# A change to a kernel

A Trainium2 kernel in raw Bass. Each change is traced through the code before it is run; then its result is given, and at the end why.

## The inputs

From the reference program:

~~~python
kernel_name = 'mk_gnn_resnorm_d1_gnn_r8_ed59f7'
~~~

The reference program's inputs, by name, type and shape:

~~~text
x: float32 [6250, 128]
src: int32 [200000]
dst: int32 [200000]
edge_attr_20: float32 [200000, 20]
edge_weight: float32 [200000]
L0_gnn_W_in2f: float32 [128, 128]
L0_gnn_W_filt1: float32 [20, 128]
L0_gnn_b_filt1: float32 [128]
L0_gnn_W_filt2: float32 [128, 128]
L0_gnn_b_filt2: float32 [128]
L0_gnn_W_out1: float32 [128, 128]
L0_gnn_b_out1: float32 [128]
L0_gnn_W_out2: float32 [128, 128]
L0_gnn_b_out2: float32 [128]
~~~

## The kernel

This version passes the check below. Parts that the changes do not touch are left out, as marked.

~~~python
import math
from contextlib import ExitStack
import concourse.bass as bass
import numpy as np
from concourse import mybir
from concourse.alu_op_type import AluOpType as ALU
P = 128
NODES, DIM, RBF = 6250, 128, 20
EDGES = 200000
TILES = 4
GROUP = TILES * P
GROUPS = -(-EDGES // GROUP)
QUAD = 4
UNIT = 24
ROUTED_AT = (3, 6, 10, 13, 17, 20, 23)
PER_UNIT = len(ROUTED_AT)
# ... lines 17 to 19 left out
UNITS = -(-GROUPS // UNIT)
SLOTS = UNITS * UNIT
# ... lines 22 to 27 left out
HALF = UNIT // 2
ROUTES = PER_UNIT * (UNITS - 1)
TABLES = 4
PER_QUAD = QUAD * TILES
PAIRS = (GROUPS + 1) // 2
STRIPS = 2
STRIP = P // STRIPS
SLOT_TILES = 7
BUCKETS = STRIPS * SLOT_TILES
BUCKET = 448
SLOT_ROWS = SLOT_TILES * P
MOVING = 3 * DIM + 2
RING = SLOT_TILES
ROW = DIM + 1
CHUNK = 4 * P
FULL_CHUNKS = NODES // CHUNK
NODE_ROWS = -(-NODES // P) * P
TABLE_ROWS = NODE_ROWS + P
WINDOW_ROWS = TABLE_ROWS
LAST_H = WINDOW_ROWS - FULL_CHUNKS * CHUNK
# ... lines 48 to 50 left out
ROUND = 1.5 * 2.0 ** 23
BAND = 32
WEIGHT_COL = HALF * TILES
WINDOW_COL = 2 * HALF * TILES
SLOT_COL = WINDOW_COL + HALF
COLS = SLOT_COL + 4 * TILES
# ... lines 57 to 73 stand in the diff
ACT = mybir.ActivationFunctionType
AX_X = mybir.AxisListType.X
# ... lines 76 to 94 left out
def is_at(g, n):
    return isinstance(g[0], int) and g[1] == n
# ... lines 97 to 156 left out
    before = sum(taken((0, n), y) is not None for n in range(m[1]) for y in range(RING))
# ... lines 158 to 164 left out
def chunk_number(c):
    return 2 * c[0] + c[1]
def after_chunk(c):
    return 2 * c[0] + (c[1] + 1)
def landed_chunk(c):
    return 16 * c[0] + 16 * (c[1] // 2 + 1)
# ... lines 171 to 176 left out
def build(nc, t):
    with ExitStack() as ctx:
        def sb(name, shape, dt):
            return ctx.enter_context(nc.sbuf_tensor(name, shape, dt))
        def sem(name):
            return ctx.enter_context(nc.semaphore(name))
# ... lines 183 to 188 left out
        h_parts = dram("h_parts", (WINDOW_ROWS, 3 * DIM), BF16)
# ... lines 190 to 192 left out
        def at(offset, name, shape, dt):
            return nc.alloc_sbuf_tensor_at(name, shape, dt, offset=arena + offset)
# ... lines 195 to 202 left out
        minus_ln2 = sb("minus_ln2", [P, P], F32)
        ones_bias = sb("ones_bias", [P, P], BF16)
        w_in = sb("w_in", [P, DIM], F32)
        w_f1 = sb("w_f1", [P, DIM], F32)
        w_f2 = sb("w_f2", [P, DIM], F32)
        w_o1 = sb("w_o1", [P, DIM], F32)
        w_o2 = sb("w_o2", [P, DIM], F32)
# ... lines 210 to 214 left out
        edge_cols = sb("edge_cols", [P, 2 * UNITS, COLS], F32)
# ... lines 216 to 233 left out
        x_rows_at = -(-nc.sbuf_base // 32) * 32
        sb("x_rows_space", [P, NODE_ROWS // P * DIM + 8], F32)
        x_rows = nc.alloc_sbuf_tensor_at("x_rows", [P, NODE_ROWS // P * DIM], F32, offset=x_rows_at)
        stats = sb("stats", [P, 2, 4, 6], F32)
        mean_var = sb("mean_var", [P, 2, 4, 2], F32)
# ... lines 239 to 245 stand in the diff
        rank_max = sb("rank_max", [P, 1], F32)
        crowded = sb("crowded", [P, 1], F32)
        crowd = sb("crowd", [1, 1], F32)
        local_parts = sb("local_parts", [P, ROUTES, TILES, 2], BF16)
        slot_node = sb("slot_node", [P, RING, SLOT_TILES], F32)
        src_i = at(0, "src_i", [P, SLOTS * TILES], I32)
        weight_c = at(6528, "weight_c", [P, SLOTS * TILES], F32)
        dst_g = at(13056, "dst_g", [QUADS, QUAD, GROUP], I32)
# ... lines 254 to 272 stand in the diff
        moving = at(51296, "moving", [P, TILES, MOVING], BF16)
        message_r = at(54400, "message_r", [P, TILES, DIM], F32)
        rest_r = at(56448, "rest_r", [P, TILES, DIM], F32)
        h_rows = at(0, "h_rows", [P, 2, TILES, 3, DIM], BF16)
        h_sum = at(6144, "h_sum", [P, 2, GROUP], F32)
# ... lines 278 to 285 left out
        zeros = nc.alloc_sbuf_tensor_at("zeros", [P, TABLE_ROWS // (FIFTHS * P) * DIM], F32, offset=x_rows_at)
        pre_psum = ctx.enter_context(nc.psum_tensor("pre_psum", [P, 2, GROUP], F32))
        both_psum = ctx.enter_context(nc.psum_tensor("both_psum", [P, 2, GROUP], F32))
        unit_psum = ctx.enter_context(nc.psum_tensor("unit_psum", [P, 2, GROUP], F32))
        total_psum = ctx.enter_context(nc.psum_tensor("total_psum", [P, 2, GROUP], F32))
# ... lines 291 to 297 stand in the diff
        dve_step = sem("dve_step")
# ... lines 299 to 307 stand in the diff
        dst_i_loaded = [sem(f"dst_i_loaded{b}") for b in range(2)]
        window_loaded = [sem(f"window_loaded{i}") for i in range(QUAD)]
# ... lines 310 to 315 left out
        table_added = [sem(f"table_added{k}") for k in range(TABLES)]
        rows_gathered = [sem(f"rows_gathered{b}") for b in range(2)]
        h_sum_step, pool_turns = sem("h_sum_step"), sem("pool_turns")
        x_rows_loaded = sem("x_rows_loaded")
        parts_loaded = [sem(f"parts_loaded{b}") for b in range(2)]
        e_half, e_agg_t, e_agg_sb = sem("e_half"), sem("e_agg_t"), sem("e_agg_sb")
        e_pre, e_clamp, e_exp, e_ln, e_hidden = (sem(n) for n in ("e_pre", "e_clamp", "e_exp", "e_ln", "e_hidden"))
# ... lines 323 to 329 stand in the diff
        ring_done, node_done, hot_done = sem("ring_done"), sem("node_done"), sem("hot_done")
        taken_done, acc_done = sem("taken_done"), sem("acc_done")
        filter_psum, gather_psum = both_psum[:, 0, :], both_psum[:, 1, :]
        block = ctx.enter_context(nc.Block())
        def run_groups(eng, step):
# ... lines 335 to 339 left out
            for i in range(LAST_UNIT, GROUPS + 4):
                step((0, i))
        def run_units(eng, unit, rest):
            for u in range(-1, PEELED):
                unit((0, u * UNIT))
# ... lines 345 to 357 stand in the diff
            with eng.Fori(0, CHUNK_PAIRS) as j:
                step((j, CHUNK_FILL))
                step((j, CHUNK_FILL + 1))
            for i in range(CHUNK_FILL + 2 * CHUNK_PAIRS, CHUNKS + 3):
                step((0, i))
# ... lines 363 to 368 stand in the diff
                eng.wait_ge(s, through(g0, kind))
        def rows_landed(eng, g, kind):
            g0 = last_before(g, kind, QUAD)
            if g0 is not None:
                for k in range(TABLES):
# ... lines 374 to 399 stand in the diff
                         ).then_inc(spans_stored, 16)
            sp.wait_ge(dst16_made, 1)
            sp.dma_start(dst16.rearrange("(p e) -> p e", p=QUADS), dst_g16[:, :]).then_inc(edges16_stored, 16)
            sp.wait_ge(src16_made, 1)
            sp.dma_start(src16.rearrange("(p e) -> p e", p=QUADS), src_g16[:, :]).then_inc(edges16_stored, 16)
            sp.wait_ge(spans_stored, 32)
            sp.dma_start(base_all[:, :], base_d.partition_broadcast(P)).then_inc(spans_loaded, 16)
            sp.dma_start(spread_row[:, :], spread_d.partition_broadcast(1)).then_inc(spans_loaded, 16)
            def load_features(quad):
                b = quad[1] % 2
                if not isinstance(quad[0], int) or quad[1] >= 2:
                    sp.wait_ge(pre_done, through_pair((quad[0], 2 * quad[1] - 3)))
                sp.dma_start(f_t[:, b, :], t["f_t"][bass.ds(quad_number(quad) * P, P), :]).then_inc(f_loaded[b], 16)
            def load_dst(g):
                i = g[1] % QUAD
                done_with(sp, pick_done, g, every, QUAD)
                sp.dma_start(dst_b[:, i, :], dst16[bass.ds(number(g) * GROUP, GROUP)].partition_broadcast(P)
                             ).then_inc(dst_b_loaded[i], 16)
            def load_src(g, kind):
                i = g[1] % QUAD
                done_with(sp, same_done, g, kind, QUAD)
# ... lines 421 to 441 stand in the diff
                i = g[1] % QUAD
                start = sp.value_load(base_row[0:1, bass.ds(number(g), 1)], min_val=0, max_val=3 * (NODES - 1))
                done_with(sp, gather_done, g, every, QUAD)
                sp.dma_start(window[:, i, :],
                             h_parts.rearrange("n (k d) -> (n k) d", k=3)[bass.ds(start, P), :]
                             ).then_inc(window_loaded[i], 16)
            def load_dst_rows(quad):
                b = quad[1] % 2
                if not isinstance(quad[0], int) or quad[1] >= 2:
                    for k in range(2):
                        sp.wait_ge(rows_gathered[k], 128 * (UNIT // QUAD) * quad[0] + 128 * (quad[1] - 1))
                sp.dma_start(dst_i[:, b, :], t["dst_cols"][:, bass.ds(quad_number(quad) * PER_QUAD, PER_QUAD)]
# ... lines 454 to 460 stand in the diff
                sp.dma_start(x_rows[:, full // P * DIM:NODE_ROWS // P * DIM], t["x"][full:NODE_ROWS, :]
                             ).then_inc(x_rows_loaded, 16)
# ... lines 463 to 470 stand in the diff
                if not isinstance(g[0], int) or g[1] >= QUAD:
                    load_dst(g)
                load_window(g)
                if plain(g[1]) and (not isinstance(g[0], int) or g[1] >= QUAD):
# ... lines 475 to 504 left out
            def load_tables(c):
                b, tiles = c[1] % 2, tiles_of(c)
# ... lines 507 to 517 left out
        def _(pool):
# ... lines 519 to 526 left out
            pool.iota(row_id[:, :], pattern=[[0, 1]], base=0, channel_multiplier=1,
                      allow_small_or_imprecise_dtypes=True).then_inc(consts_made, 1)
            pool.iota(spare_row[:, :], pattern=[[0, 1]], base=NODE_ROWS, channel_multiplier=1,
                      allow_small_or_imprecise_dtypes=True).then_inc(consts_made, 1)
            pool.iota(order_bits[:, :], pattern=[[0, 1]], base=63 + 127, channel_multiplier=-1
                      ).then_inc(consts_made, 1)
            pool.wait_ge(const_step, 2)
            pool.affine_select(out=earlier[:, :], in_=earlier[:, :], compare_op=ALU.is_ge, fill=0.0, base=-1,
                               pattern=[[1, P]], channel_multiplier=-1).then_inc(consts_made, 1)
            pool.affine_select(out=ident[:, :], in_=ident[:, :], compare_op=ALU.not_equal, fill=1.0, base=0,
# ... lines 537 to 546 stand in the diff
            def scatter(g, kind):
# ... lines 548 to 558 stand in the diff
                        pool.sem_inc(pool_turns, 1)
                    pool.indirect_dma_start(tables[table], bass.IndirectOffsetOnAxis(index[:, i, k:k + 1], 0),
                                            total[:, i, k, 0:DIM], None, compute_op=ALU.add
                                            ).then_inc(table_added[table], 16)
            def gather(g):
                i, quad = g[1] % QUAD, (g[0], g[1] // QUAD)
                pool.wait_ge(dst_i_loaded[quad[1] % 2], quad_landed(quad))
                done_with(pool, h_dst_done, g, every, 2)
                pool.sem_inc(pool_turns, 1)
# ... lines 568 to 580 left out
            with pool.If(is_narrow):
                run_groups(pool, step_narrow)
# ... lines 583 to 590 stand in the diff
                if is_chunk(c):
                    b, n = c[1] % 2, tiles_of(c) * DIM
                    pool.wait_ge(parts_loaded[b], 16 * TABLES * c[0] + 16 * TABLES * (c[1] // 2 + 1))
                    previous(pool, e_agg_t, c, after_chunk)
                    pool.tensor_tensor(half_sum[:, b, 0:n], parts[:, b, 0, 0:n], parts[:, b, 1, 0:n],
                                       ALU.add).then_inc(e_half, 1)
            run_last_layers(pool, last_layers)
        @block.scalar
        def _(act):
            for dest, name in ((w_in, "w_in"), (w_f2, "w_f2"), (w_o2, "w_o2")):
                act.dma_start(dest[:, :], t[name]).then_inc(consts_loaded, 16)
            for dest, name in ((b_f2, "b_f2"), (b_o2, "b_o2")):
                act.dma_start(dest[:, :], t[name].partition_broadcast(P)).then_inc(consts_loaded, 16)
# ... lines 604 to 632 stand in the diff
            is_narrow = act.value_load(narrow[0:1, 0:1], min_val=0, max_val=1)
# ... lines 634 to 674 left out
            def weigh_h_dst(g, kind):
# ... lines 676 to 684 left out
                for k in range(TILES):
# ... lines 686 to 688 left out
                    last = act.activation(h_dst[:, b, d], source, ACT.Copy,
# ... lines 690 to 906 left out
            def last_layers(i):
# ... lines 908 to 923 left out
                if is_chunk(c):
                    b, tiles = c[1] % 2, tiles_of(c)
# ... lines 926 to 934 left out
            for b in range(2):
                act.wait_ge(out_stored[b], landed_chunk((0, CHUNKS - 1 - (CHUNKS - 1 - b) % 2)))
        @block.vector
        def _(dve):
            dve.wait_ge(dst_loaded, 16)
            dve.tensor_reduce(dst_low[:, :], dst_g[:, :, :], AX_X, ALU.min).then_inc(spans_made, 1)
            dve.tensor_reduce(dst_high[:, :], dst_g[:, :, :], AX_X, ALU.max).then_inc(dve_step, 1)
            dve.wait_ge(spans_made, 1)
# ... lines 943 to 950 stand in the diff
                                         ).then_inc(order_made, 1)
                dve.wait_ge(order_made, 1)
                order = order_bits[:, 0:1].bitcast(F32)
                dve.tensor_scalar(order_twice[:, :], order, 2.0, None, ALU.mult).then_inc(order_made, 1)
                dve.tensor_copy(message[:, :, :, DIM:ROW].rearrange("p b k a -> p (b k a)"),
                                order.to_broadcast([P, 3 * TILES])).then_inc(order_made, 1)
                dve.tensor_scalar(row_third[:, :], row_id[:, :], 1.0, 1.0 / 3.0, ALU.subtract, ALU.mult
                                  ).then_inc(order_made, 1)
                dve.wait_ge(order_made, 4)
                dve.tensor_scalar(row_up[:, :], row_third[:, :], ROUND, None, ALU.add).then_inc(order_made, 1)
                dve.wait_ge(order_made, 5)
                dve.tensor_scalar(row_node[:, :], row_up[:, :], ROUND, None, ALU.subtract).then_inc(order_made, 1)
            def make_biases():
                dve.wait_ge(consts_loaded, 16 * 8)
                dve.wait_ge(bias_mm, 1)
                dve.tensor_tensor(bias_tmp[:, 0, 0, :], total_psum[:, 0, 0:DIM], b_f2[:, :], ALU.add
                                  ).then_inc(dve_step, 1)
                dve.tensor_tensor(bias_tmp[:, 1, 0, :], total_psum[:, 0, DIM:2 * DIM], b_o2[:, :], ALU.add
                                  ).then_inc(dve_step, 1)
                steps = 6
                for part in range(3):
                    dve.wait_ge(dve_step, steps)
                    dve.tensor_copy(bias_hi[:, :, part, :], bias_tmp[:, :, part, :]).then_inc(dve_step, 1)
                    steps += 1
                    if part < 2:
                        dve.wait_ge(dve_step, steps)
                        dve.tensor_tensor(bias_tmp[:, :, part + 1, :], bias_tmp[:, :, part, :], bias_hi[:, :, part, :],
                                          ALU.subtract).then_inc(dve_step, 1)
                        steps += 1
                dve.memset(bias_f[:, :, :], 0.0).then_inc(dve_step, 1)
                dve.memset(bias_o[:, :, :], 0.0).then_inc(dve_step, 1)
                dve.wait_ge(dve_step, steps + 2)
                for which, dest in enumerate((bias_f, bias_o)):
                    for part in range(3):
                        q = 32 * part
                        dve.tensor_copy(dest[q:q + 1, :, :], bias_hi[q:q + 1, which:which + 1, part, :]
# ... lines 987 to 1041 stand in the diff
                dve.tensor_scalar(edge_cols[:, :, WINDOW_COL:WINDOW_COL + HALF],
                                  base_all[:, :].rearrange("p (h i) -> p h i", i=HALF), row_node[:, 0:1], None, ALU.add
                                  ).then_inc(window_cols_made, 1)
                dve.tensor_scalar(base_row[:, :], base_all[0:1, :], 3.0, None, ALU.mult).then_inc(dve_step, 1)
                dve.tensor_reduce(widest[:, :], spread_row[:, :], AX_X, ALU.max).then_inc(dve_step, 1)
                dve.wait_ge(dve_step, 3)
                dve.wait_ge(crowd_mm, 1)
                dve.tensor_scalar(crowd[:, :], unit_psum[0:1, 0, 0:1], float(EDGES), widest[:, :], ALU.mult, ALU.add
                                  ).then_inc(dve_step, 1)
                dve.wait_ge(dve_step, 4)
# ... lines 1052 to 1074 stand in the diff
                if not exists(g):
                    return
# ... lines 1077 to 1093 left out
            def finish_hidden(pair):
                if not exists_pair(pair):
                    return
                first = pair[1] % 2 * 2
# ... lines 1098 to 1465 left out
            def last_layers(i):
# ... lines 1467 to 1474 left out
                if is_chunk(c):
                    b, tiles = c[1] % 2, tiles_of(c)
                    dve.wait_ge(e_inv, after_chunk(c))
                    previous(dve, out_stored[b], c, landed_chunk)
                    for k in range(tiles):
                        d = slice(k * DIM, (k + 1) * DIM)
                        last = dve.tensor_scalar(out_rows[:, b, d], y_rows[:, b, d], mean_var[:, b, k, 0:1],
# ... lines 1482 to 1484 left out
                if is_chunk(c):
                    b, tiles = c[1] % 2, tiles_of(c)
# ... lines 1487 to 1492 left out
                    for k in range(tiles):
                        last = dve.bn_stats(stats[:, b, k, :], y_rows[:, b, k * DIM:(k + 1) * DIM])
# ... lines 1495 to 1497 left out
                    for k in range(tiles):
                        last = dve.bn_aggr(mean_var[:, b, k, :], stats[:, b, k, :])
                    last.then_inc(e_aggr, 1)
                c = i
                if is_chunk(c):
                    b, n = c[1] % 2, tiles_of(c) * P
                    dve.wait_ge(e_ln, after_chunk(c))
                    dve.scalar_tensor_tensor(hidden[:, b, 0:n], pre_psum[:, b, 0:n], b_o1[:, 0:1], soft[:, b, 0:n],
                                             ALU.add, ALU.max).then_inc(e_hidden, 1)
            dve.wait_ge(x_rows_loaded, 32)
# ... lines 1508 to 1548 stand in the diff
                if not exists_pair(pair):
                    return
                quad = (pair[0], pair[1] // 2)
                pe.wait_ge(f_loaded[quad[1] % 2], quad_landed(quad))
                if not isinstance(pair[0], int) or pair[1] > 0:
                    pe.wait_ge(hidden_done, through_pair((pair[0], pair[1] - 1)))
                for a in range(2):
                    row = (2 * (pair[1] % 2) + a) * BAND
                    last = pe.matmul(pre_psum[:, a, :], w_f1[row:row + BAND, :], f_t[row:row + BAND, quad[1] % 2, :],
                                     start=True, stop=True)
                last.then_inc(pre_done, 1)
            def second_layer(g):
# ... lines 1561 to 1566 left out
                for k in range(TILES):
                    d = slice(k * DIM, (k + 1) * DIM)
                    last = pe.matmul(filter_psum[:, d], hidden[:, g[1] % QUAD, k * P:(k + 1) * P], w_f2[:, :],
                                     start=False, stop=(k == TILES - 1))
                last.then_inc(filter_done, 1)
            def sum_repeated(g, kind):
# ... lines 1573 to 1578 left out
                for k in range(TILES):
                    d = slice(k % 2 * ROW, (k % 2 + 1) * ROW)
                    last = pe.matmul(total_psum[:, k // 2, d], same[:, b, k, :], message[:, b, k, :],
                                     start=True, stop=True)
                last.then_inc(total_mm_done, 1)
            def gather(g):
# ... lines 1585 to 1590 left out
                for k in range(TILES):
                    last = pe.matmul(gather_psum[:, k * DIM:(k + 1) * DIM], pick[:, g[1] % 2, k * P:(k + 1) * P],
                                     window[:, i, :], start=True, stop=True)
                last.then_inc(gather_done, 1)
            def route(m, k):
# ... lines 1596 to 1607 left out
                for tile in range(TILES):
                    last = pe.matmul(unit_psum[:, k % 2, 0:MOVING], route_hot[:, tile, k * P:(k + 1) * P],
                                     moving[:, tile, :], start=(tile == 0), stop=(tile == TILES - 1))
                last.then_inc(route_mm_done, 1)
            def sum_slots(m, x):
# ... lines 1613 to 1615 left out
                first, final = x == first_taken(m), x == last_taken(m)
# ... lines 1617 to 1622 left out
                for part in range(3):
                    for strip in range(STRIPS):
                        rows = slice(strip * STRIP, (strip + 1) * STRIP)
# ... lines 1626 to 1890 left out
~~~

## The check

Each version is built for the chip and then run in the instruction-level simulator with its race detector on. The run must end, and the outputs must be finite and agree with the reference within bounds. A version can fail by a data race, a semaphore race, a deadlock, NaN or inf, wrong values, a read of memory that it has not written, or a refusal by the build. The simulator fills memory that was never written with NaN and refuses most reads of bytes that still belong to an earlier tile. The race detector takes semaphore waits and drains, with what follows from them, as order. Queue order serves between TensorE's matmuls and transposes, except in the row-tile case below; on another engine it does not order a compute instruction's write after an earlier compute instruction's read, whatever the distance. It also counts as data races, when nothing orders them, two engines on one PSUM bank and 32-partition quadrant, reads included; two matmuls from different row tiles of one tiling mode into one bank and quadrant; and two Pool instructions in which different Q7 cores both read or both write the same 16 partitions, the cores being counted from each operand's start partition. A wait on an engine's compute instruction covers its earlier compute instructions. Most reads of SBUF or PSUM bytes last written under another tensor's name are refused, padding included.

## Change 1, to the kernel above

~~~diff
--- before.py
+++ after.py
@@ -57,17 +57,20 @@
 LN2 = math.log(2.0)
 EXP_ARG_MAX = 41.0
 EPS = 1e-5
-META_HOTS, META_STEPS = 20, 49
+H_BUFFERS = 4
+X_PARTS = (0, 4, 8, 13)
+ZEROS_BY_CHUNK = (0, 2, 4, 6, 8, 9, 11, 12, 14, 15, 17, 18, 19, 20)
 CONSTS = 10
 BIAS_ROWS = 96
 CHUNKS = FULL_CHUNKS + 1
 CHUNK_FILL = 4
 CHUNK_PAIRS = (FULL_CHUNKS - 2 - CHUNK_FILL) // 2
 FIFTHS = 5
-ZEROED = 16 * FIFTHS * TABLES
+ZEROED = 16 * FIFTHS
 assert LAST_OUT == P and LAST_H == 2 * P and RBF < BAND and QUAD * BAND == P
-assert TABLE_ROWS % (FIFTHS * P) == 0 and FULL_CHUNKS // 2 - 1 == FIFTHS
+assert TABLE_ROWS % (FIFTHS * P) == 0
 assert BUCKETS * BUCKET == NODE_ROWS > NODES and RING == PER_UNIT == SLOT_TILES and UNIT % 4 == 0 and HALF % 4 == 0
+assert X_PARTS[-1] == CHUNKS == len(ZEROS_BY_CHUNK) - 1 < BUCKETS and ZEROS_BY_CHUNK[-1] >= FIFTHS * TABLES
 assert LAST_UNIT < GROUPS <= LAST_UNIT + 7
 F32, BF16 = mybir.dt.float32, mybir.dt.bfloat16
 I32, U16 = mybir.dt.int32, mybir.dt.uint16
@@ -239,7 +242,10 @@
         ln_var = sb("ln_var", [P, 2, 4], F32)
         inv_dev = sb("inv_dev", [P, 2, 4], F32)
         eps_col = sb("eps_col", [P, 1], F32)
-        acc_t = sb("acc_t", [P, NODE_ROWS], F32)
+        acc_at = -(-nc.sbuf_base // 32) * 32
+        sb("acc_space", [P, WINDOW_ROWS + 8], F32)
+        acc_t = nc.alloc_sbuf_tensor_at("acc_t", [P, NODE_ROWS], F32, offset=acc_at)
+        x_t = nc.alloc_sbuf_tensor_at("x_t", [P, WINDOW_ROWS], F32, offset=acc_at)
         node_iota = sb("node_iota", [P, SLOT_ROWS], U16)
         earlier = sb("earlier", [P, P], BF16)
         ones_col = sb("ones_col", [P, 1], F32)
@@ -254,19 +260,18 @@
         src_g = at(21248, "src_g", [QUADS, QUAD, GROUP], I32)
         dst_g16 = at(29440, "dst_g16", [QUADS, QUAD * GROUP], U16)
         src_g16 = at(33536, "src_g16", [QUADS, QUAD * GROUP], U16)
-        x_t = at(37632, "x_t", [P, 2, CHUNK], F32)
-        h_out = at(41728, "h_out", [P, 2, 4, 3, DIM], BF16)
-        h_rest = at(47872, "h_rest", [P, 2, 4, DIM], F32)
-        bucket = at(51968, "bucket", [P, ROUTES * TILES], F32)
-        local = at(53760, "local", [P, ROUTES * TILES], F32)
-        src_r = at(55552, "src_r", [P, ROUTES * TILES], I32)
-        in_bucket = at(58496, "in_bucket", [P, BUCKETS, ROUTES * TILES], BF16)
-        rank = at(71040, "rank", [P, ROUTES * TILES], F32)
-        rank_part = at(72832, "rank_part", [P, ROUTES * TILES], F32)
-        bias_tmp = at(74880, "bias_tmp", [P, 2, 3, DIM], F32)
-        bias_hi = at(77952, "bias_hi", [P, 2, 3, DIM], BF16)
-        base_all = at(79488, "base_all", [P, SLOTS], F32)
-        spread_row = at(81120, "spread_row", [1, SLOTS], F32)
+        h_out = at(37632, "h_out", [P, H_BUFFERS, 4, 3, DIM], BF16)
+        h_rest = at(49920, "h_rest", [P, 2, 4, DIM], F32)
+        bucket = at(54016, "bucket", [P, ROUTES * TILES], F32)
+        local = at(55808, "local", [P, ROUTES * TILES], F32)
+        src_r = at(57600, "src_r", [P, ROUTES * TILES], I32)
+        in_bucket = at(60544, "in_bucket", [P, BUCKETS, ROUTES * TILES], BF16)
+        rank = at(73088, "rank", [P, ROUTES * TILES], F32)
+        rank_part = at(74880, "rank_part", [P, 2, ROUTES * TILES], F32)
+        bias_tmp = at(78720, "bias_tmp", [P, 2, 3, DIM], F32)
+        bias_hi = at(81792, "bias_hi", [P, 2, 3, DIM], BF16)
+        base_all = at(83328, "base_all", [P, SLOTS], F32)
+        spread_row = at(84960, "spread_row", [1, SLOTS], F32)
         ring = at(0, "ring", [P, RING, SLOT_TILES, MOVING], BF16)
         scat_hot = at(37856, "scat_hot", [P, RING, BUCKET], BF16)
         route_hot = at(44128, "route_hot", [P, TILES, SLOT_ROWS], BF16)
@@ -291,7 +296,7 @@
         dst_loaded, src_loaded = sem("dst_loaded"), sem("src_loaded")
         src_cols_loaded, cols_loaded, consts_loaded = sem("src_cols_loaded"), sem("cols_loaded"), sem("consts_loaded")
         src_routed_loaded = sem("src_routed_loaded")
-        zeros_made, tables_zeroed = sem("zeros_made"), sem("tables_zeroed")
+        zeros_made, tables_zeroed = sem("zeros_made"), [sem(f"table_zeroed{k}") for k in range(TABLES)]
         const_step, consts_made = sem("const_step"), sem("consts_made")
         dst16_made, src16_made, edges16_stored = sem("dst16_made"), sem("src16_made"), sem("edges16_stored")
         spans_made, spans_stored, spans_loaded = sem("spans_made"), sem("spans_stored"), sem("spans_loaded")
@@ -299,9 +304,9 @@
         cols_made, window_cols_made, flag_made = sem("cols_made"), sem("window_cols_made"), sem("flag_made")
         order_made = sem("order_made")
         bias_mm, bias_made = sem("bias_mm"), sem("bias_made")
-        x_t_loaded = [sem(f"x_t_loaded{b}") for b in range(2)]
+        x_t_loaded = sem("x_t_loaded")
         h_mm, h_hi, h_left, h_mid, h_lo = (sem(n) for n in ("h_mm", "h_hi", "h_left", "h_mid", "h_lo"))
-        h_stored = [sem(f"h_stored{b}") for b in range(2)]
+        h_stored = [sem(f"h_stored{b}") for b in range(H_BUFFERS)]
         f_loaded = [sem(f"f_loaded{b}") for b in range(2)]
         dst_b_loaded = [sem(f"dst_b_loaded{i}") for i in range(QUAD)]
         src_b_loaded = [sem(f"src_b_loaded{i}") for i in range(QUAD)]
@@ -323,7 +328,9 @@
         e_out, e_row, e_stats, e_aggr = sem("e_out"), sem("e_row"), sem("e_stats"), sem("e_aggr")
         e_ln_var, e_inv, e_norm = sem("e_ln_var"), sem("e_inv"), sem("e_norm")
         out_stored = [sem(f"out_stored{b}") for b in range(2)]
-        meta_step, meta_mm, crowd_mm = sem("meta_step"), sem("meta_mm"), sem("crowd_mm")
+        bucket_step, bucket_hot, local_step = sem("bucket_step"), sem("bucket_hot"), sem("local_step")
+        count_mm, rank_taken, rank_summed = sem("count_mm"), sem("rank_taken"), sem("rank_summed")
+        slots_step, crowd_made, crowd_mm = sem("slots_step"), sem("crowd_made"), sem("crowd_mm")
         acc_zeroed = sem("acc_zeroed")
         hi_done, rest_done, mid_done, lo_done = (sem(n) for n in ("hi_done", "rest_done", "mid_done", "lo_done"))
         local_done, route_hot_done, route_mm_done = sem("local_done"), sem("route_hot_done"), sem("route_mm_done")
@@ -345,13 +352,9 @@
             with eng.Fori(0, LOOPS) as j:
                 unit((j, PEELED * UNIT))
             rest()
-        def run_chunks(eng, step, last):
-            step((0, 0), CHUNK // P)
-            step((0, 1), CHUNK // P)
-            with eng.Fori(0, FULL_CHUNKS // 2 - 1) as j:
-                step((j, 2), CHUNK // P)
-                step((j, 3), CHUNK // P)
-            step((0, FULL_CHUNKS), last // P)
+        def run_chunks(step):
+            for n in range(CHUNKS):
+                step((0, n), (LAST_H if n == CHUNKS - 1 else CHUNK) // P)
         def run_last_layers(eng, step):
             for i in range(-2, CHUNK_FILL):
                 step((0, i))
@@ -363,6 +366,9 @@
         def previous(eng, s, c, count, n=2):
             if not isinstance(c[0], int) or c[1] >= n:
                 eng.wait_ge(s, count(plus(c, -n)))
+        def h_landed(eng):
+            for b in range(H_BUFFERS):
+                eng.wait_ge(h_stored[b], 16 * len(range(b, CHUNKS, H_BUFFERS)))
         def done_with(eng, s, g, kind=every, n=0):
             g0 = last_before(g, kind, n)
             if g0 is not None:
@@ -374,26 +380,25 @@
                     eng.wait_ge(table_added[k], adds_before(g0, kind, TILES, k))
         @block.sync
         def _(sp):
-            def load_x_t(c, tiles):
-                b, n = c[1] % 2, chunk_number(c)
-                previous(sp, h_mm, c, after_chunk)
-                sp.dma_start(x_t[:, b, 0:tiles * P], t["x_t"][:, bass.ds(n * CHUNK, tiles * P)]
-                             ).then_inc(x_t_loaded[b], 16)
+            def load_x_t(part):
+                rows = slice(X_PARTS[part] * CHUNK, min(X_PARTS[part + 1] * CHUNK, WINDOW_ROWS))
+                sp.dma_start(x_t[:, rows], t["x_t"][:, rows]).then_inc(x_t_loaded, 16)
             def store_h(c, tiles):
-                b, n = c[1] % 2, chunk_number(c)
                 sp.wait_ge(h_lo, after_chunk(c))
-                sp.dma_start(h_parts[bass.ds(n * CHUNK, tiles * P), :].rearrange("(p t) d -> p t d", t=tiles),
-                             h_out[:, b, 0:tiles, :, :].rearrange("p t k d -> p t (k d)")
-                             ).then_inc(h_stored[b], 16)
+                sp.dma_start(h_parts[bass.ds(chunk_number(c) * CHUNK, tiles * P), :]
+                             .rearrange("(p t) d -> p t d", t=tiles),
+                             h_out[:, c[1] % H_BUFFERS, 0:tiles, :, :].rearrange("p t k d -> p t (k d)")
+                             ).then_inc(h_stored[c[1] % H_BUFFERS], 16)
             sp.dma_start(dst_g[:, :, :], t["dst"].rearrange("(p g e) -> p g e", p=QUADS, e=GROUP)
                          ).then_inc(dst_loaded, 16)
+            load_x_t(0)
             sp.dma_start(src_r[:, :], t["src_routed"]).then_inc(src_routed_loaded, 16)
-            sp.dma_start(src_i[:, :], t["src_cols"]).then_inc(src_cols_loaded, 16)
-            load_x_t((0, 0), CHUNK // P)
-            load_x_t((0, 1), CHUNK // P)
-            sp.dma_start(weight_c[:, :], t["weight_cols"]).then_inc(cols_loaded, 16)
             sp.dma_start(src_g[:, :, :], t["src"].rearrange("(p g e) -> p g e", p=QUADS, e=GROUP)
                          ).then_inc(src_loaded, 16)
+            load_x_t(1)
+            load_x_t(2)
+            sp.dma_start(src_i[:, :], t["src_cols"]).then_inc(src_cols_loaded, 16)
+            sp.dma_start(weight_c[:, :], t["weight_cols"]).then_inc(cols_loaded, 16)
             sp.wait_ge(spans_made, 2)
             sp.dma_start(base_d.rearrange("(p g) -> p g", p=QUADS), dst_low[:, :]).then_inc(spans_stored, 16)
             sp.dma_start(spread_d.rearrange("(p g) -> p g", p=QUADS), dst_spread[:, :]
@@ -421,21 +426,19 @@
                 sp.dma_start(src_b[:, i, :, :].rearrange("p k e -> p (k e)"),
                              src16[bass.ds(number(g) * GROUP, GROUP)].partition_broadcast(P)
                              ).then_inc(src_b_loaded[i], 16)
-            for quad in ((0, 0), (0, 1)):
-                load_features(quad)
-            sp.wait_ge(edges16_stored, 32)
-            for i in range(QUAD):
-                load_dst((0, i))
-                if i != QUAD - 1:
-                    load_src((0, i), plain)
-            with sp.Fori(0, FULL_CHUNKS // 2 - 1) as j:
-                for b in range(2):
-                    load_x_t((j, b + 2), CHUNK // P)
-                    store_h((j, b), CHUNK // P)
-            load_x_t((0, FULL_CHUNKS), LAST_H // P)
-            store_h((0, FULL_CHUNKS - 2), CHUNK // P)
-            store_h((0, FULL_CHUNKS - 1), CHUNK // P)
-            store_h((0, FULL_CHUNKS), LAST_H // P)
+            def load_first_edges():
+                for quad in ((0, 0), (0, 1)):
+                    load_features(quad)
+                sp.wait_ge(edges16_stored, 32)
+                for i in range(QUAD):
+                    load_dst((0, i))
+                    if i != QUAD - 1:
+                        load_src((0, i), plain)
+            def store_chunk(c, tiles):
+                store_h(c, tiles)
+                if is_at(c, CHUNKS // 2):
+                    load_first_edges()
+            run_chunks(store_chunk)
             sp.wait_ge(flag_made, 1)
             is_narrow = sp.value_load(narrow[0:1, 0:1], min_val=0, max_val=1)
             def load_window(g):
@@ -454,7 +457,8 @@
                              ).then_inc(dst_i_loaded[b], 16)
             def load_rows_of_x():
                 full = FULL_CHUNKS * CHUNK
-                sp.wait_ge(tables_zeroed, ZEROED)
+                for k in range(TABLES):
+                    sp.wait_ge(tables_zeroed[k], ZEROED)
                 sp.dma_start(x_rows[:, 0:full // P * DIM].rearrange("p (c t d) -> p c t d", t=4, d=DIM),
                              t["x"][0:full, :].rearrange("(c t p) d -> p c t d", p=P, t=4)
                              ).then_inc(x_rows_loaded, 16)
@@ -463,8 +467,7 @@
             def step_narrow(g):
                 g = plus(g, 3)
                 if is_at(g, 1):
-                    for k in range(2):
-                        sp.wait_ge(h_stored[k], 16 * (FULL_CHUNKS // 2 + (k == 0)))
+                    h_landed(sp)
                     load_window((0, 0))
                 if not exists(g) or g[1] < 1:
                     return
@@ -537,10 +540,18 @@
                                pattern=[[-1, P]], channel_multiplier=1).then_inc(consts_made, 1)
             def by_half(x):
                 return x.rearrange("p (h k) -> p h k", k=HALF * TILES)
+            pool.wait_ge(src_loaded, 16)
+            pool.tensor_copy(src_g16[:, :], src_g[:, :, :].rearrange("p g e -> p (g e)")).then_inc(src16_made, 1)
             pool.wait_ge(src_cols_loaded, 16)
             pool.tensor_copy(edge_cols[:, :, 0:WEIGHT_COL], by_half(src_i[:, :])).then_inc(cols_made, 1)
             pool.wait_ge(cols_loaded, 16)
             pool.tensor_copy(edge_cols[:, :, WEIGHT_COL:WINDOW_COL], by_half(weight_c[:, :])).then_inc(cols_made, 1)
+            for b in range(1, BUCKETS):
+                pool.wait_ge(rank_taken, b + 1)
+                if b > 1:
+                    pool.wait_ge(rank_summed, b - 1)
+                pool.tensor_tensor(rank[:, :], rank[:, :], rank_part[:, b % 2, :], ALU.add).then_inc(rank_summed, 1)
+            pool.wait_ge(h_mm, CHUNKS)
             pool.memset(acc_t[:, :], 0.0).then_inc(acc_zeroed, 1)
             pool.wait_ge(flag_made, 1)
             is_narrow = pool.value_load(narrow[0:1, 0:1], min_val=0, max_val=1)
@@ -548,11 +559,12 @@
                 i = g[1] % QUAD
                 pool.wait_ge(total_done, through(g, kind))
                 pool.wait_ge(index_done, through(g, kind))
-                if is_at(g, 0):
-                    pool.wait_ge(tables_zeroed, ZEROED)
                 pool.sem_inc(pool_turns, 1)
                 for k in range(tiles_in(g)):
                     table = table_of(g, kind, k)
+                    if is_at(g, 0):
+                        pool.wait_ge(tables_zeroed[table], ZEROED)
+                        pool.sem_inc(pool_turns, 1)
                     added = adds_before(g, kind, k, table)
                     if not isinstance(g[0], int) or added > 0:
                         pool.wait_ge(table_added[table], added)
@@ -583,8 +595,7 @@
                 pool.wait_ge(route_mm_done, through_tile((0, ROUTES - 1), SLOT_TILES - 1))
             with pool.Else():
                 pool.wait_ge(cols_made, 2)
-                for b in range(2):
-                    pool.wait_ge(h_stored[b], 16 * (FULL_CHUNKS // 2 + (b == 0)))
+                h_landed(pool)
                 run_groups(pool, step_general)
             def last_layers(i):
                 c = plus(i, 1)
@@ -604,29 +615,25 @@
             def zero(k, fifth):
                 rows = bass.ds(fifth * (TABLE_ROWS // FIFTHS), TABLE_ROWS // FIFTHS)
                 act.dma_start(tables[k][rows, :].rearrange("(p r) d -> p (r d)", p=P), zeros[:, :]
-                              ).then_inc(tables_zeroed, 16)
+                              ).then_inc(tables_zeroed[k], 16)
             for dest, name in ((w_f1, "w_f1"), (w_o1, "w_o1")):
                 act.dma_start(dest[:, :], t[name]).then_inc(consts_loaded, 16)
             act.dma_start(b_o1[:, :], t["b_o1"].rearrange("(p a) -> p a", a=1)).then_inc(consts_loaded, 16)
             act.wait_ge(zeros_made, 1)
-            for fifth in range(2):
-                zero(0, fifth)
             act.preload_act_table_set("natural_log_exp_and_others")
             def split_h(c, tiles):
-                b = c[1] % 2
-                if not isinstance(c[0], int):
-                    for k in range(1 + b, TABLES, 2):
-                        zero(k, c[0])
-                else:
-                    zero(0, min(2 + c[1], FIFTHS - 1))
+                b, out = c[1] % 2, c[1] % H_BUFFERS
                 act.wait_ge(h_mm, after_chunk(c))
-                previous(act, h_stored[b], c, landed_chunk)
-                act.activation(h_out[:, b, 0:tiles, 0, :],
+                if c[1] >= H_BUFFERS:
+                    act.wait_ge(h_stored[out], 16 * (c[1] // H_BUFFERS))
+                act.activation(h_out[:, out, 0:tiles, 0, :],
                                pre_psum[:, b, 0:tiles * DIM].rearrange("p (t d) -> p t d", d=DIM), ACT.Copy
                                ).then_inc(h_hi, 1)
+                for n in range(ZEROS_BY_CHUNK[c[1]], min(ZEROS_BY_CHUNK[c[1] + 1], FIFTHS * TABLES)):
+                    zero(n // FIFTHS, n % FIFTHS)
                 act.wait_ge(h_left, after_chunk(c))
-                act.activation(h_out[:, b, 0:tiles, 1, :], h_rest[:, b, 0:tiles, :], ACT.Copy).then_inc(h_mid, 1)
-            run_chunks(act, split_h, LAST_H)
+                act.activation(h_out[:, out, 0:tiles, 1, :], h_rest[:, b, 0:tiles, :], ACT.Copy).then_inc(h_mid, 1)
+            run_chunks(split_h)
             act.wait_ge(consts_loaded, 16 * 8)
             act.wait_ge(consts_made, CONSTS)
             act.wait_ge(flag_made, 1)
@@ -943,8 +950,6 @@
             dve.wait_ge(dve_step, 1)
             dve.tensor_tensor(dst_spread[:, :], dst_high[:, :], dst_low[:, :], ALU.subtract).then_inc(spans_made, 1)
             dve.tensor_copy(dst_g16[:, :], dst_g[:, :, :].rearrange("p g e -> p (g e)")).then_inc(dst16_made, 1)
-            dve.wait_ge(src_loaded, 16)
-            dve.tensor_copy(src_g16[:, :], src_g[:, :, :].rearrange("p g e -> p (g e)")).then_inc(src16_made, 1)
             def make_order():
                 dve.wait_ge(consts_made, CONSTS)
                 dve.tensor_single_scalar(order_bits[:, :], order_bits[:, :], 23, op=ALU.arith_shift_left
@@ -987,55 +992,47 @@
                                         .to_broadcast([1, TILES, DIM])).then_inc(bias_made, 1)
             def place_routed():
                 dve.wait_ge(src_routed_loaded, 16)
-                dve.wait_ge(consts_made, CONSTS)
-                dve.tensor_scalar(rank_part[:, :], src_r[:, :], 0.5 - BUCKET / 2, 1.0 / BUCKET, ALU.add, ALU.mult
-                                  ).then_inc(meta_step, 1)
-                dve.wait_ge(meta_step, 1)
-                dve.tensor_scalar(rank[:, :], rank_part[:, :], ROUND, None, ALU.add).then_inc(meta_step, 1)
-                dve.wait_ge(meta_step, 2)
-                dve.tensor_scalar(bucket[:, :], rank[:, :], ROUND, None, ALU.subtract).then_inc(meta_step, 1)
-                dve.wait_ge(meta_step, 3)
+                dve.tensor_scalar(rank_part[:, 0, :], src_r[:, :], 0.5 - BUCKET / 2, 1.0 / BUCKET, ALU.add, ALU.mult
+                                  ).then_inc(bucket_step, 1)
+                dve.wait_ge(bucket_step, 1)
+                dve.tensor_scalar(rank[:, :], rank_part[:, 0, :], ROUND, None, ALU.add).then_inc(bucket_step, 1)
+                dve.wait_ge(bucket_step, 2)
+                dve.tensor_scalar(bucket[:, :], rank[:, :], ROUND, None, ALU.subtract).then_inc(bucket_step, 1)
+                dve.wait_ge(bucket_step, 3)
                 for b in range(BUCKETS):
                     dve.tensor_scalar(in_bucket[:, b, :], bucket[:, :], float(b), None, ALU.is_equal
-                                      ).then_inc(meta_step, 1)
+                                      ).then_inc(bucket_hot, 1)
                 dve.scalar_tensor_tensor(local[:, :], bucket[:, :], -float(BUCKET), src_r[:, :], ALU.mult, ALU.add
-                                         ).then_inc(meta_step, 1)
-                steps = 3 + BUCKETS + 1
-                dve.wait_ge(meta_step, steps)
+                                         ).then_inc(local_step, 1)
+                dve.wait_ge(local_step, 1)
                 nodes = local[:, :].rearrange("p (g k) -> p g k", k=TILES)
-                dve.tensor_copy(local_parts[:, :, :, 0], nodes).then_inc(meta_step, 1)
-                steps += 1
-                dve.wait_ge(meta_step, steps)
+                dve.tensor_copy(local_parts[:, :, :, 0], nodes).then_inc(local_step, 1)
+                dve.wait_ge(local_step, 2)
                 dve.tensor_tensor(local_parts[:, :, :, 1], nodes, local_parts[:, :, :, 0], ALU.subtract
-                                  ).then_inc(meta_step, 1)
-                steps += 1
-                assert steps == META_HOTS
-                for b in range(BUCKETS):
-                    dve.wait_ge(meta_mm, b + 1)
-                    part = rank if b == 0 else rank_part
-                    dve.wait_ge(meta_step, steps)
-                    dve.tensor_tensor(part[:, :], unit_psum[:, b % 2, 0:ROUTES * TILES], in_bucket[:, b, :], ALU.mult
-                                      ).then_inc(meta_step, 1)
-                    steps += 1
-                    if b:
-                        dve.wait_ge(meta_step, steps)
-                        dve.tensor_tensor(rank[:, :], rank[:, :], rank_part[:, :], ALU.add).then_inc(meta_step, 1)
-                        steps += 1
-                assert steps == META_STEPS - 2
-                dve.wait_ge(meta_step, steps)
+                                  ).then_inc(local_step, 1)
+            def take_ranks(b):
+                dve.wait_ge(count_mm, b + 1)
+                dve.wait_ge(bucket_hot, BUCKETS)
+                if b >= 3:
+                    dve.wait_ge(rank_summed, b - 2)
+                part = rank[:, :] if b == 0 else rank_part[:, b % 2, :]
+                dve.tensor_tensor(part, unit_psum[:, b % 2, 0:ROUTES * TILES], in_bucket[:, b, :], ALU.mult
+                                  ).then_inc(rank_taken, 1)
+            def place_slots():
+                dve.wait_ge(rank_summed, BUCKETS - 1)
+                dve.tensor_reduce(rank_max[:, :], rank[:, :], AX_X, ALU.max).then_inc(crowd_made, 1)
+                dve.wait_ge(crowd_made, 1)
+                dve.tensor_scalar(crowded[:, :], rank_max[:, :], float(STRIP) - 0.5, None, ALU.is_gt
+                                  ).then_inc(crowd_made, 1)
                 places = (bucket[:, :].rearrange("p (u c) -> p u c", c=PER_UNIT * TILES),
                           rank[:, :].rearrange("p (u c) -> p u c", c=PER_UNIT * TILES))
                 slots = edge_cols[:, 0:2 * (UNITS - 1), SLOT_COL:COLS].rearrange("p (u h) c -> p u h c", h=2)
                 n = FIRST_ROUTED * TILES
                 for half, c, d in ((0, slice(0, n), slice(0, n)), (1, slice(n, PER_UNIT * TILES), slice(0, 4 * TILES))):
                     dve.scalar_tensor_tensor(slots[:, :, half, d], places[0][:, :, c], float(STRIP), places[1][:, :, c],
-                                             ALU.mult, ALU.add).then_inc(meta_step, 1)
-                dve.memset(slots[:, :, 0, n:4 * TILES], 0.0).then_inc(meta_step, 1)
-                dve.memset(edge_cols[:, 2 * (UNITS - 1):2 * UNITS, SLOT_COL:COLS], 0.0).then_inc(meta_step, 1)
-                dve.tensor_reduce(rank_max[:, :], rank[:, :], AX_X, ALU.max).then_inc(meta_step, 1)
-                dve.wait_ge(meta_step, steps + 5)
-                dve.tensor_scalar(crowded[:, :], rank_max[:, :], float(STRIP) - 0.5, None, ALU.is_gt
-                                  ).then_inc(meta_step, 1)
+                                             ALU.mult, ALU.add).then_inc(slots_step, 1)
+                dve.memset(slots[:, :, 0, n:4 * TILES], 0.0).then_inc(slots_step, 1)
+                dve.memset(edge_cols[:, 2 * (UNITS - 1):2 * UNITS, SLOT_COL:COLS], 0.0).then_inc(slots_step, 1)
             def judge_windows():
                 dve.wait_ge(spans_loaded, 32)
                 dve.wait_ge(order_made, 6)
@@ -1052,23 +1049,28 @@
                 dve.tensor_scalar(narrow[:, :], crowd[:, :], float(WINDOW_NODES) - 0.5, None, ALU.is_lt
                                   ).then_inc(flag_made, 1)
             def split_h(c, tiles):
-                b = c[1] % 2
+                b, out = c[1] % 2, c[1] % H_BUFFERS
                 dve.wait_ge(h_hi, after_chunk(c))
                 previous(dve, h_mid, c, after_chunk)
+                previous(dve, h_lo, c, after_chunk)
                 dve.tensor_tensor(h_rest[:, b, 0:tiles, :],
                                   pre_psum[:, b, 0:tiles * DIM].rearrange("p (t d) -> p t d", d=DIM),
-                                  h_out[:, b, 0:tiles, 0, :], ALU.subtract).then_inc(h_left, 1)
+                                  h_out[:, out, 0:tiles, 0, :], ALU.subtract).then_inc(h_left, 1)
+                take_ranks(c[1])
                 dve.wait_ge(h_mid, after_chunk(c))
                 dve.wait_ge(h_left, after_chunk(c))
-                dve.tensor_tensor(h_out[:, b, 0:tiles, 2, :], h_rest[:, b, 0:tiles, :], h_out[:, b, 0:tiles, 1, :],
+                dve.tensor_tensor(h_out[:, out, 0:tiles, 2, :], h_rest[:, b, 0:tiles, :], h_out[:, out, 0:tiles, 1, :],
                                   ALU.subtract).then_inc(h_lo, 1)
-                if is_at(c, 0):
-                    make_order()
-                if is_at(c, 1):
-                    place_routed()
-                    judge_windows()
-                    make_biases()
-            run_chunks(dve, split_h, LAST_H)
+            make_order()
+            place_routed()
+            run_chunks(split_h)
+            for b in range(CHUNKS, BUCKETS):
+                take_ranks(b)
+            place_slots()
+            judge_windows()
+            make_biases()
+            dve.wait_ge(slots_step, 4)
+            dve.wait_ge(local_step, 3)
             dve.wait_ge(flag_made, 1)
             is_narrow = dve.value_load(narrow[0:1, 0:1], min_val=0, max_val=1)
             def compare_src(g, kind):
@@ -1508,41 +1510,44 @@
             run_last_layers(dve, last_layers)
         @block.tensor
         def _(pe):
-            pe.wait_ge(consts_loaded, 16 * 8)
-            pe.wait_ge(consts_made, CONSTS)
-            pe.matmul(total_psum[:, 0, 0:DIM], minus_ln2[:, :], w_f2[:, :], start=True, stop=True)
-            pe.matmul(total_psum[:, 0, DIM:2 * DIM], minus_ln2[:, :], w_o2[:, :], start=True, stop=True
-                      ).then_inc(bias_mm, 1)
-            def count_in_buckets():
-                for b in range(BUCKETS):
-                    counts = unit_psum[:, b % 2, 0:ROUTES * TILES].rearrange("p (g k) -> p g k", k=TILES)
-                    here = in_bucket[:, b, :].rearrange("p (g k) -> p g k", k=TILES)
-                    pe.wait_ge(meta_step, META_HOTS)
-                    if b >= 2:
-                        pe.wait_ge(meta_step, META_HOTS + (1 if b == 2 else 2 * b - 4))
-                    pe.matmul(counts, earlier[:, :], here, start=True, stop=False)
-                    for a in range(1, TILES):
-                        last = pe.matmul(counts[:, :, a:TILES], ones_bias[:, :], here[:, :, 0:TILES - a],
-                                         start=False, stop=(a == TILES - 1))
-                    last.then_inc(meta_mm, 1)
-                pe.wait_ge(meta_step, META_STEPS + 4)
-                pe.matmul(unit_psum[0:1, 0, 0:1], crowded[:, 0:1], ones_col[:, 0:1], start=True, stop=True
-                          ).then_inc(crowd_mm, 1)
+            def make_biases():
+                pe.matmul(total_psum[:, 0, 0:DIM], minus_ln2[:, :], w_f2[:, :], start=True, stop=True)
+                pe.matmul(total_psum[:, 0, DIM:2 * DIM], minus_ln2[:, :], w_o2[:, :], start=True, stop=True
+                          ).then_inc(bias_mm, 1)
+            def count_in_bucket(b):
+                counts = unit_psum[:, b % 2, 0:ROUTES * TILES].rearrange("p (g k) -> p g k", k=TILES)
+                here = in_bucket[:, b, :].rearrange("p (g k) -> p g k", k=TILES)
+                pe.wait_ge(bucket_hot, b + 1)
+                if b >= 2:
+                    pe.wait_ge(rank_taken, b - 1)
+                pe.matmul(counts, earlier[:, :], here, start=True, stop=False)
+                for a in range(1, TILES):
+                    last = pe.matmul(counts[:, :, a:TILES], ones_bias[:, :], here[:, :, 0:TILES - a],
+                                     start=False, stop=(a == TILES - 1))
+                last.then_inc(count_mm, 1)
             def node_features(c, tiles):
-                b = c[1] % 2
-                pe.wait_ge(x_t_loaded[b], landed_chunk(c))
+                b, n = c[1] % 2, chunk_number(c) * CHUNK
+                pe.wait_ge(x_t_loaded, 16 * sum(first <= c[1] for first in X_PARTS))
                 previous(pe, h_left, c, after_chunk)
-                x3 = x_t[:, b, 0:tiles * P].rearrange("d (p k) -> d k p", k=tiles)
+                x3 = x_t[:, n:n + tiles * P].rearrange("d (p k) -> d k p", k=tiles)
                 for k in range(tiles):
                     last = pe.matmul(pre_psum[:, b, k * DIM:(k + 1) * DIM], x3[:, k, :], w_in[:, :],
                                      start=True, stop=True)
                 last.then_inc(h_mm, 1)
-                if is_at(c, 1):
-                    count_in_buckets()
-            run_chunks(pe, node_features, LAST_H)
+                count_in_bucket(c[1])
+            pe.wait_ge(consts_loaded, 16 * 8)
+            pe.wait_ge(consts_made, CONSTS)
+            run_chunks(node_features)
+            for b in range(CHUNKS, BUCKETS):
+                count_in_bucket(b)
+            make_biases()
+            pe.wait_ge(crowd_made, 2)
+            pe.wait_ge(rank_taken, BUCKETS)
+            pe.matmul(unit_psum[0:1, 0, 0:1], crowded[:, 0:1], ones_col[:, 0:1], start=True, stop=True
+                      ).then_inc(crowd_mm, 1)
             pe.wait_ge(bias_made, 6)
             pe.wait_ge(order_made, 6)
-            pe.wait_ge(h_left, FULL_CHUNKS + 1)
+            pe.wait_ge(h_left, CHUNKS)
             pe.wait_ge(flag_made, 1)
             is_narrow = pe.value_load(narrow[0:1, 0:1], min_val=0, max_val=1)
             def first_layer(pair):
~~~

### Trace

1. Hunks in order, without judgement.
 - Constants: META_* go; H_BUFFERS=4, X_PARTS, ZEROS_BY_CHUNK arrive; ZEROED becomes 80.
 - `acc_t` and `x_t` share `acc_at` inside `acc_space`.
 - Arena: `h_out` has 4 buffers, `rank_part` has 2, later offsets move.
 - Semaphores: `tables_zeroed` becomes a list per table; `x_t_loaded` shrinks from a list of two to one; `h_stored` grows to four; `meta_step` is split into several.
 - `run_chunks` is unrolled; `h_landed` is new.
 - SP: three `load_x_t` parts queued early, `store_chunk`, `load_first_edges` after chunk 6.
 - Pool: the src_g16 cast, rank sums, and the `acc_t` memset after h_mm; scatter waits per table.
 - ACT: zero schedule and four-deep `h_out`.
 - DVE: make_order and place_routed first, `take_ranks` per chunk, `place_slots` later.
 - PE: `count_in_bucket` per chunk, biases and the crowd matmul last.

2. Constants and layout. EDGES 200000 / 512 gives GROUPS 391, UNITS 17, SLOTS 408, ROUTES 112. CHUNKS = 12+1 = 13, matching X_PARTS[-1]; ZEROS_BY_CHUNK has 14 entries and ends at 20 = 5*4; BUCKETS = 14 > 13. `h_out` takes 4*4*3*128*2 = 12288, so 37632 to 49920. `h_rest` 4096 ends at 54016, `bucket` at 55808, `local` at 57600, `src_r` at 59392 before 60544, `in_bucket` 12544 at 73088, `rank` at 74880, `rank_part` 3584 at 78464 before 78720, `bias_tmp` at 81792, `bias_hi` at 83328, `base_all` at 84960. `spread_row` ends at 86592, 3840 above the old 82752. No overlap among these. The full SBUF total cannot be formed, because the arena size is in left-out lines.

3. Shared bytes of `acc_t` and `x_t`. `x_t` is 6400 columns, `acc_t` 6272, and the space has 6408. Can the memset hit `x_t` while it is read? `pool.wait_ge(h_mm, CHUNKS)` requires 13 increments, the last from the matmuls of chunk 12. The memset writes `acc_t` under its own name before use. Ordered after the reads.

4. Rank pipeline. DVE b=0 writes `rank`, b=1 `rank_part[1]`, b=2 `rank_part[0]`, b=3 `rank_part[1]` again. At b=3 the wait is `rank_summed` >= 1, which is Pool's sum of b=1, the last reader. At b=13 the wait is 11, the sum of b=11. Pool at b=2 waits rank_taken 3 and rank_summed 1, so its own earlier write of `rank` is covered. The early use of `rank_part[0]` is covered by `bucket_step` 2. In PSUM, PE count b writes unit_psum bank b%2 after `rank_taken` >= b-1, the take of b-2. These dependencies hold.

5. Could the chunk chain hang? Chunk 0: PE issues h_mm and count 0 (bucket_hot 1, from place_routed). ACT then makes h_hi, DVE makes h_left and take 0. Chunk 2: PE needs h_left 1 and rank_taken 1, both from chunk 0. Chunk 12: PE needs h_left 11 and rank_taken 11, and DVE's take 12 needs rank_summed 10, from Pool, whose earlier waits are on SP loads queued without dependence. After the loop, take 13 needs count_mm 14; the crowd matmul needs crowd_made 2 and rank_taken 14, which DVE gives before `judge_windows` waits crowd_mm. SP's `load_first_edges` needs edges16_stored 32, fed by casts that do not need h. No cycle in printed lines.

6. h split. Chunk 4 reuses `h_out` buffer 0: ACT waits h_stored[0] >= 16, and one store precedes it; chunk 12 waits 48 after three stores. No later store of that buffer can be in flight, since it needs h_lo of the waiting chunk. `h_rest[b]` is rewritten after h_mid and h_lo of chunk c-2. pre_psum is rewritten after h_left(c-2), which itself follows h_hi(c-2). `h_landed` waits 64, 48, 48, 48, total 13 stores. Sound.

7. Zeroing. Chunk 0 issues n=0,1 and chunk 12 issues n=19; five DMAs per table give 80, and each wait is for the full 80. A full count over a group in flight is unambiguous.

8. Now `x_t_loaded`, one semaphore. SP issues `load_x_t(0)`, then `src_r`, `src_g`, `load_x_t(1)`, `load_x_t(2)`, with no wait between them. Each does `.then_inc(x_t_loaded, 16)` into the same semaphore. PE waits `16 * sum(first <= c[1] for first in X_PARTS)`: 16 for chunks 0 to 3, 32 for 4 to 7, 48 for 8 to 12. Does 16 mean part 0 has landed? All three DMAs can be in flight when PE waits. The Trainium skill, in "DMA: Bandwidth & Descriptors", says that a DMA's increment is made of separate completions by the engines, that completion is not FIFO per issuing queue, and that two in-flight DMAs on one semaphore let an early threshold be met by the later one's partial counts.

9. Is there something else that orders part 0 before parts 1 and 2? SP's next wait is `spans_made`, after all three issues. PE waits `consts_loaded` and `consts_made`; the first counts ACT-issued loads visible in the printed lines, and neither depends on `x_t` in any printed line. `src_routed_loaded` and `src_cols_loaded` concern other DMAs: PE has learned of neither before its wait for 16, nor of `src_cols_loaded` before its wait for 32. So the wait for 16, and that for 32, can be met by different increments. The previous code kept one semaphore per buffer and reissued only after `h_mm`, so this ambiguity is new. The consequence in data is PE reading `x_t[:, 0:512]` while part 0 may still be writing.

10. Remaining places. `dve_step` still reads 1, then 3, 4, and 6 in make_biases. `crowded` is written before crowd_made 2. `slots_step` totals 4 and `local_step` 3. The four sub-block writes into edge_cols are disjoint from Pool's columns 0 to 96. Whether route_hot and scat_hot, which cover the `h_out` bytes, follow h_landed is in left-out lines.

11. Weighing: the three unordered DMAs on `x_t_loaded` are met at PE's first chunk and are independent of timing for a detector that checks which increments can satisfy a wait. The data race on `x_t` is its consequence, so the semaphore finding comes first. The doubt left is whether the checker credits one queue's DMAs with in-order completion. The forecast is a semaphore race on `x_t_loaded`.

Verdict before the run: it fails with a semaphore race (chance of passing: 27 in 100).

### Result

The version failed with a semaphore race.

~~~text
SemaphoreRace: PE (I-16261) waits for semaphore $126 x_t_loaded >= 16, which can be met by SP (I-91) (incremented it to 16) and also by SP (I-95) (incremented it to 48): on hardware the wait may pass after either.
~~~

## Trying a fix

Steps 8 and 9 already found this fault: the wait of PE (I-16261) for `x_t_loaded >= 16` can be met by SP (I-91) or SP (I-95), two of the unordered `load_x_t` parts. Each part gets its own semaphore, which also mends the waits for 32.

~~~diff
--- before.py
+++ after.py
@@ -305,5 +305,5 @@
         order_made = sem("order_made")
         bias_mm, bias_made = sem("bias_mm"), sem("bias_made")
-        x_t_loaded = sem("x_t_loaded")
+        x_t_loaded = [sem(f"x_t_loaded{part}") for part in range(len(X_PARTS) - 1)]
         h_mm, h_hi, h_left, h_mid, h_lo = (sem(n) for n in ("h_mm", "h_hi", "h_left", "h_mid", "h_lo"))
         h_stored = [sem(f"h_stored{b}") for b in range(H_BUFFERS)]
@@ -383,5 +383,5 @@
             def load_x_t(part):
                 rows = slice(X_PARTS[part] * CHUNK, min(X_PARTS[part + 1] * CHUNK, WINDOW_ROWS))
-                sp.dma_start(x_t[:, rows], t["x_t"][:, rows]).then_inc(x_t_loaded, 16)
+                sp.dma_start(x_t[:, rows], t["x_t"][:, rows]).then_inc(x_t_loaded[part], 16)
             def store_h(c, tiles):
                 sp.wait_ge(h_lo, after_chunk(c))
@@ -1528,5 +1528,5 @@
             def node_features(c, tiles):
                 b, n = c[1] % 2, chunk_number(c) * CHUNK
-                pe.wait_ge(x_t_loaded, 16 * sum(first <= c[1] for first in X_PARTS))
+                pe.wait_ge(x_t_loaded[sum(first <= c[1] for first in X_PARTS) - 1], 16)
                 previous(pe, h_left, c, after_chunk)
                 x3 = x_t[:, n:n + tiles * P].rearrange("d (p k) -> d k p", k=tiles)
~~~

Each semaphore now gets one increment of 16, so no other DMA can meet its wait. Chunks 0 to 3 select part 0, 4 to 7 part 1 and 8 to 12 part 2, which match the loaded columns. Two more semaphores are taken, and their full count rests on left-out lines. A race behind the first, most likely where the arena is reused over `h_out`, remains possible, but the printed waits hold. Chance of passing: 78 in 100.

The patched version passed the check.

The run confirms that one semaphore per part satisfies the check, and it showed no further fault. The patched version was not run on a chip. The patch cures the fault and gives up nothing of the change: the three loads may still be in flight together, and PE still waits only for the part that its chunk reads. It costs two more semaphores. The printed lines show no other place to mend.

## Why change 1 failed

The deciding rule is in the Trainium skill, "DMA: Bandwidth & Descriptors": a count shared by DMAs in flight together can be filled by completions of a later one, so a value below the full sum names no DMA. The earlier kernel had one semaphore per buffer, and `previous(sp, h_mm, c, after_chunk)` held the reissue. On hardware, PE could read columns of `x_t` before they land; no run of this kernel on a chip is shown.

The trace in hindsight. Steps 8 and 9 decided it, and their thresholds recount correctly.

Step 10's claim that the four sub-block writes into `edge_cols` are disjoint from Pool's columns holds: HALF is 12 and TILES 4, so WINDOW_COL is 96, Pool writes columns 0 to 95, and the sub-blocks start at SLOT_COL, which is 108.

Step 5 is not exact where it says that Pool's earlier waits are on SP loads: `pool.wait_ge(const_step, 2)` also stands before the rank sums, and what raises `const_step` is in left-out lines.

Step 10 is not exact either where it says that `route_hot` and `scat_hot` cover the bytes of `h_out`. They start at 37856 and `h_out` at 37632; its first bytes are shared with `ring`, which takes 7 * 7 * 386 * 2 = 37828 bytes from 0. The order of the writes to `ring` after `h_landed` therefore matters too, and it is in left-out lines.

The passing run of the patched version bears out the trace on the rank pipeline, the chunk chain and the layout, and settles the doubt on the space total, for this check only. Step 10's point on `route_hot` and `scat_hot`, and step 2's on the total, rested on left-out lines.

To carry over. When several DMAs share one semaphore, as after a change that merges per-buffer semaphores, check each wait on it: can a DMA that the wait does not count be in flight before the wait passes, together with one that it counts? If so, the wait does not show that the DMAs it counts have landed.
